# A change to a kernel

A Trainium2 kernel in raw Bass. Each change is traced through the code before it is run; then its result is given, and at the end why.

## The inputs

From the reference program:

~~~python
kernel_name = 'mk_adaln_d1_jaxref_r8_610ca8'
~~~

The reference program's inputs, by name, type and shape:

~~~text
L0_attn_hidden_states: float32 [1, 1024, 512]
L0_attn_scales_q: float32 [4, 4096]
L0_attn_scales_k: float32 [4, 1024]
L0_attn_scales_v: float32 [4, 1024]
L0_attn_scales_o: float32 [32, 512]
L0_attn_qw_q: int32 [512, 4096]
L0_attn_qw_k: int32 [512, 1024]
L0_attn_qw_v: int32 [512, 1024]
L0_attn_qw_o: int32 [4096, 512]
L0_ffn_W_gate: float16 [1792, 512]
L0_ffn_W_up: float16 [1792, 512]
L0_ffn_W_down: float16 [512, 1792]
L0_c: float32 [1, 512]
L0_wmod: float32 [512, 3072]
~~~

## The kernel

This version passes the check below. Parts that the changes do not touch are left out, as marked.

~~~python
from contextlib import ExitStack
import concourse.bass as bass
from concourse import mybir
ALU = mybir.AluOpType
ACT = mybir.ActivationFunctionType
AX = mybir.AxisListType
F32 = mybir.dt.float32
F32R = mybir.dt.float32r
BF16 = mybir.dt.bfloat16
F16 = mybir.dt.float16
I32 = mybir.dt.int32
P = 128
S, H = 1024, 512
NH, NKV, HD = 32, 8, 128
HPG = NH // NKV
M = 1792
KT = H // P
ST = S // P
QB = 512
NB = S // QB
TPB = QB // P
UNITS = NB * HPG
TILES = UNITS * TPB
JOBS = 2 + 2 * HPG
JWK, JWV, JWQ, JWO = 0, 1, 2, 2 + HPG
SCALE = float(HD) ** -0.5
EPS = 1e-5
ZERO = 8.0
MT = M // P
NSMALL = 256
def f32(ap):
    return ap.bitcast(F32)
class Allocator:
    def __init__(self, nc, ctx):
        self.nc, self.ctx = nc, ctx
    def sbuf(self, name, shape, dt=F32):
        return self.ctx.enter_context(self.nc.sbuf_tensor(name, shape, dt))
    def psum(self, name, shape, dt=F32):
        return self.ctx.enter_context(self.nc.psum_tensor(name, shape, dt))
    def sem(self, name):
        return self.ctx.enter_context(self.nc.semaphore(name))
def normalise_phase(nc, tag, x_dram, x_sb, wmod_dram, c_dram, ident, hT_hi, hT_lo):
    ctx = ExitStack()
    with ctx:
# ... lines 45 to 55 left out
        mod_loaded, silu_done, mod_ready, mod_copied = (sem(n) for n in ("mod_loaded", "silu_done", "mod_ready",
                                                                         "mod_copied"))
        x_loaded = [sem(f"x_loaded{b}") for b in range(NB)]
        stats_done, aggr_done, var_done, std_done, rstd_done, xn_done = (
            sem(n) for n in ("stats_done", "aggr_done", "var_done", "std_done", "rstd_done", "xn_done"))
# ... lines 61 to 63 left out
        def _(sp):
            if x_sb is None:
                for b in range(NB):
                    sp.dma_start(x[:, b * TPB:(b + 1) * TPB, :],
                                 x_dram[b * QB:(b + 1) * QB, :].rearrange("(t p) n -> p t n", p=P))\
                        .then_inc(x_loaded[b], 16)
        @block.gpsimd
        def _(pool):
            pool.dma_start(c_col[:, :], c_dram).then_inc(mod_loaded, 16)
            pool.dma_start(wmod[:, :, :], wmod_dram.rearrange("(t p) n -> p t n", p=P)).then_inc(mod_loaded, 16)
        @block.vector
        def _(dve):
            for b in range(NB):
                tiles = range(b * TPB, (b + 1) * TPB)
                if x_sb is None:
                    dve.wait_ge(x_loaded[b], 16)
                for i in tiles:
                    dve.bn_stats(stats[:, i, :], x[:, i, :]).then_inc(stats_done, 1)
                for i in tiles:
                    dve.wait_ge(stats_done, i + 1)
                    dve.bn_aggr(mv[:, i, :], stats[:, i, :]).then_inc(aggr_done, 1)
                half = slice(b * TPB, (b + 1) * TPB)
                dve.wait_ge(aggr_done, (b + 1) * TPB)
                dve.tensor_scalar(std[:, half], mv[:, half, 1], EPS, None, ALU.add).then_inc(var_done, 1)
                dve.wait_ge(std_done, b + 1)
                dve.reciprocal(rstd[:, half], std[:, half]).then_inc(rstd_done, 1)
                dve.wait_ge(rstd_done, b + 1)
                for i in tiles:
                    dve.tensor_scalar(xn[:, i, :], x[:, i, :], mv[:, i, 0:1], rstd[:, i:i + 1],
                                      ALU.subtract, ALU.mult).then_inc(xn_done, 1)
            dve.wait_ge(mod_ready, 1)
            dve.tensor_copy(mod[:, :], ps_mod[:, 0:2 * KT]).then_inc(mod_copied, 1)
            dve.tensor_scalar(scale1[:, :], ps_mod[:, KT:2 * KT], 1.0, None, ALU.add).then_inc(mod_copied, 1)
            for n in range(NB * KT):
                b, kt = n // KT, n % KT
                c = slice(b * QB, (b + 1) * QB)
                dve.wait_ge(hi_done, n + 1)
                dve.tensor_tensor(hT_lo[:, kt, c], z[:, n % 2, :], f32(hT_hi[:, kt, c]),
                                  ALU.subtract).then_inc(lo_done, 1)
        @block.scalar
        def _(act):
            for b in range(NB):
                half = slice(b * TPB, (b + 1) * TPB)
                act.wait_ge(var_done, b + 1)
                act.activation(std[:, half], std[:, half], ACT.Sqrt).then_inc(std_done, 1)
            act.wait_ge(mod_loaded, 32)
            act.activation(c_silu[:, :], c_col[:, :], ACT.Silu).then_inc(silu_done, 1)
            act.wait_ge(mod_copied, 2)
            for n in range(NB * KT):
                b, kt = n // KT, n % KT
                act.wait_ge(turned, n + 1)
                if n >= 2:
                    act.wait_ge(lo_done, n - 1)
                act.activation(z[:, n % 2, :], ps_t[:, n % 2, :], ACT.Identity, bias=mod[:, kt:kt + 1],
                               scale=scale1[:, kt:kt + 1]).then_inc(modulated, 1)
                act.wait_ge(modulated, n + 1)
                act.copy(hT_hi[:, kt, b * QB:(b + 1) * QB], z[:, n % 2, :]).then_inc(hi_done, 1)
        @block.tensor
        def _(pe):
            pe.wait_ge(silu_done, 1)
            for j in range(2 * KT):
                for kt in range(KT):
                    mm = pe.matmul(ps_mod[:, j:j + 1], wmod[:, kt, j * P:(j + 1) * P], c_silu[:, kt:kt + 1],
                                   start=(kt == 0), stop=(kt == KT - 1))
            mm.then_inc(mod_ready, 1)
            for n in range(NB * KT):
                b, kt = n // KT, n % KT
                if kt == 0:
                    pe.wait_ge(xn_done, (b + 1) * TPB)
                if n >= 2:
                    pe.wait_ge(modulated, n - 1)
                for t in range(TPB):
                    mm = pe.transpose(ps_t[:, n % 2, t * P:(t + 1) * P], xn[:, b * TPB + t, kt * P:(kt + 1) * P],
                                      ident[:, :])
                mm.then_inc(turned, 1)
def chunks_of(n):
    b, t = n // (HPG * TPB), n % TPB
    first = n if b == 0 else HPG * TPB + 2 * (n - HPG * TPB)
    width = b * TPB + t + 1
    return [(first + k, TPB * k, min(TPB, width - TPB * k)) for k in range(b + 1)]
CHUNKS = HPG * TPB * 3
def attention_phase(nc, hT_hi, hT_lo, acc, ident, identb, maskb, wjobs, sjobs, cos_dram, sin_dram, r_scratch):
    ctx = ExitStack()
    with ctx:
# ... lines 148 to 150 left out
        kT_hi, kT_lo = sbuf("kT_hi", [P, S], F32R), sbuf("kT_lo", [P, S], F32R)
        v_hi, v_lo = sbuf("v_hi", [P, ST, HD], F32R), sbuf("v_lo", [P, ST, HD], F32R)
        wk_hi, wk_lo = sbuf("wk_hi", [P, KT, HD], F32R), sbuf("wk_lo", [P, KT, HD], F32R)
        wv_hi, wv_lo = sbuf("wv_hi", [P, KT, HD], F32R), sbuf("wv_lo", [P, KT, HD], F32R)
        wq_hi = [sbuf(f"wq_hi{h}", [P, KT, HD], F32R) for h in range(HPG)]
        wq_lo = [sbuf(f"wq_lo{h}", [P, KT, HD], F32R) for h in range(HPG)]
        wo_hi = [sbuf(f"wo_hi{h}", [P, H], F32R) for h in range(HPG)]
        wo_lo = [sbuf(f"wo_lo{h}", [P, H], F32R) for h in range(HPG)]
        w_int, w_scale = sbuf("w_int", [P, 2, H], I32), sbuf("w_scale", [P, 2, H])
        w_full = sbuf("w_full", [P, 2, H])
# ... lines 161 to 164 left out
        vT = probs[:, 0, :]
        roped_k = sbuf("roped_k", [P, NB, QB])
        pT_hi, pT_lo = sbuf("pT_hi", [P, ST, QB], F32R), sbuf("pT_lo", [P, ST, QB], F32R)
        ctx_hi, ctx_lo = sbuf("ctx_hi", [P, HPG, QB], F32R), sbuf("ctx_lo", [P, HPG, QB], F32R)
        ctx_full = sbuf("ctx_full", [P, QB])
        r_spread = sbuf("r_spread", [P, 2, QB])
# ... lines 171 to 174 left out
        SCORES = [ps[:, 0:2, :].rearrange("p a n -> p (a n)"), ps[:, 2:4, :].rearrange("p a n -> p (a n)")]
        TURN, CTX, PROJ = [ps[:, 4, :], ps[:, 5, :]], ps[:, 6, :], ps[:, 7, :]
        tables_loaded = sem("tables_loaded")
        w_loaded = [sem("w_loaded0"), sem("w_loaded1")]
        w_dequant, w_hi_done, w_lo_done = sem("w_dequant"), sem("w_hi_done"), sem("w_lo_done")
        k_proj, k_swapped, k_cos, k_sin, k_roped, k_hi_done, k_lo_done = (
            sem(n) for n in ("k_proj", "k_swapped", "k_cos", "k_sin", "k_roped", "k_hi_done", "k_lo_done"))
        v_proj, v_copied, v_turned, v_hi_done, v_lo_done = (
            sem(n) for n in ("v_proj", "v_copied", "v_turned", "v_hi_done", "v_lo_done"))
        q_proj, q_swapped, q_cos, q_sin, q_roped, q_hi_done, q_lo_done = (
            sem(n) for n in ("q_proj", "q_swapped", "q_cos", "q_sin", "q_roped", "q_hi_done", "q_lo_done"))
        scores_ready, max_ready, probs_ready = sem("scores_ready"), sem("max_ready"), sem("probs_ready")
        turn_ready, turn_hi, turn_lo = sem("turn_ready"), sem("turn_hi"), sem("turn_lo")
        recip_ready, r_stored, r_loaded = sem("recip_ready"), sem("r_stored"), sem("r_loaded")
        ctx_ready, ctx_scaled, ctx_hi_done, ctx_lo_done = (
            sem(n) for n in ("ctx_ready", "ctx_scaled", "ctx_hi_done", "ctx_lo_done"))
        out_ready, out_added = sem("out_ready"), sem("out_added")
        block = ctx.enter_context(nc.Block())
        OUT_AT = (HPG + 1, 0)
        OUT_SLOTS = ((0, 1), (0, 2), (1, 0), (1, 1))
        def over_groups(eng, body):
            body(0, True, False)
            with eng.Fori(1, NKV - 1) as g:
                body(g, False, False)
            body(NKV - 1, False, True)
        JOBS_IN = ([], [], [JWO], [JWO + 1, JWO + 2], [JWO + 3, JWQ], [JWK, JWQ + 1], [JWV, JWQ + 2], [JWQ + 3])
        AHEAD = JWO
        def jobs_in(g, u, last):
            before = sum(len(x) for x in JOBS_IN[:u])
            jobs = []
            for i, k in enumerate(JOBS_IN[u]):
                if k >= JWO:
                    jobs.append((g, k, AHEAD + g * JOBS + before + i, (before + i) % 2))
                elif not last:
                    jobs.append((g + 1, k, AHEAD + g * JOBS + before + i, (before + i) % 2))
            return jobs
        def all_jobs(g, last):
            return [j for u in range(UNITS) for j in jobs_in(g, u, last)]
        def out_tile(g, u, t, first):
            for b, start in enumerate(OUT_AT):
                if (u - start, t) in OUT_SLOTS and not (b == 1 and first):
                    i = OUT_SLOTS.index((u - start, t))
                    return b, i, g * ST + i - (TPB if b == 1 else 0)
            return None
        def q_quarters(u, t, last):
            if last and u + 2 >= UNITS:
                return []
            if u in OUT_AT:
                return {3: [0, 1, 2, 3]}.get(t, [])
            if u - 1 in OUT_AT:
                return {2: [0, 1], 3: [2, 3]}.get(t, [])
            return {1: [0], 2: [1, 2], 3: [3]}.get(t, [])
        def ctx_split_slot(u):
            return (u + 2, 2) if u == HPG else (u + 2, 0)
        def w_parts(k):
            if k == JWK:
                hi, lo = wk_hi, wk_lo
            elif k == JWV:
                hi, lo = wv_hi, wv_lo
            elif k < JWO:
                hi, lo = wq_hi[k - JWQ], wq_lo[k - JWQ]
            else:
                return wo_hi[k - JWO][:, :], wo_lo[k - JWO][:, :]
            return hi[:, :, :].rearrange("p t n -> p (t n)"), lo[:, :, :].rearrange("p t n -> p (t n)")
        def turned_parts(n, j0, nj):
            b, t = n // (HPG * TPB), n % TPB
            at = j0 + TPB * (1 - b)
            return pT_hi[:, at:at + nj, t * P:(t + 1) * P], pT_lo[:, at:at + nj, t * P:(t + 1) * P]
        def chunk(bank, nj):
            return TURN[bank][:, 0:nj * P].rearrange("p (j q) -> p j q", q=P)
        KEYS, VALUES = [ps[:, 0, :], ps[:, 1, :]], [ps[:, 2, :], ps[:, 3, :]]
        VTURN = ps[:, 4:6, :].rearrange("p a n -> p (a n)")
        @block.sync
        def _(sp):
            def load_job(g, k, slot):
                sp.dma_start(w_int[:, slot, :], wjobs[g, k]).then_inc(w_loaded[slot], 16)
                sp.dma_start(w_scale[:, slot, :], sjobs[g, k].partition_broadcast(P)).then_inc(w_loaded[slot], 16)
            def spread_recip(g, u, loads):
                sp.wait_ge(recip_ready, g * UNITS + u + 1)
                sp.dma_start(r_scratch[u % 2].rearrange("(t p) -> p t", p=P), row_recip[:, u % 2, :],
                             allow_slow_non_contiguous=True).then_inc(r_stored, 16)
                for job in loads:
                    load_job(*job)
                sp.wait_ge(r_stored, (g * UNITS + u + 1) * 16)
                sp.dma_start(r_spread[:, u % 2, :], r_scratch[u % 2].partition_broadcast(P)).then_inc(r_loaded, 16)
            for k in range(AHEAD):
                if k >= 2:
                    sp.wait_ge(w_dequant, k - 1)
                load_job(0, k, k % 2)
                if k == 1:
                    sp.dma_start(cosT[:, :], cos_dram).then_inc(tables_loaded, 16)
                    sp.dma_start(sinT[:, :], sin_dram).then_inc(tables_loaded, 16)
            for g, k, number, slot in all_jobs(0, False)[:2]:
                sp.wait_ge(w_dequant, number - 1)
                load_job(g, k, slot)
            def body(g, first, last):
                jobs = [(x[0], x[1]) for x in all_jobs(g, last)[2:]]
                if not last:
                    jobs += [(g + 1, JWO), (g + 1, JWO + 1)]
                for u in range(UNITS):
                    done = jobs_in(g, u, last)
                    loads = [(*jobs.pop(0), x[3]) for x in done if jobs]
                    spread_recip(g, u, loads)
            over_groups(sp, body)
        @block.gpsimd
        def _(pool):
            pool.memset(f32(pT_hi[:, 5, 0:P]), 0.0)
            pool.memset(f32(pT_lo[:, 5, 0:P]), 0.0)
            pool.memset(f32(pT_hi[:, 7, 2 * P:3 * P]), 0.0)
            pool.memset(f32(pT_lo[:, 7, 2 * P:3 * P]), 0.0).then_inc(ctx_lo_done, 1)
            def w_lo(number, k, slot):
                hi, lo = w_parts(k)
                pool.wait_ge(w_hi_done, number + 1)
                pool.tensor_tensor(lo, w_full[:, slot, :], f32(hi), ALU.subtract).then_inc(w_lo_done, 1)
            def q_add(unit):
                pool.wait_ge(q_sin, unit + 1)
                pool.tensor_tensor(roped[:, :], cosed[:, :], sined[:, :], ALU.add).then_inc(q_roped, 1)
            def ctx_lo_part(g, u):
                pool.wait_ge(ctx_hi_done, g * UNITS + u + 1)
                pool.tensor_tensor(ctx_lo[:, u % HPG, :], ctx_full[:, :], f32(ctx_hi[:, u % HPG, :]),
                                   ALU.subtract).then_inc(ctx_lo_done, 1)
            for k in range(AHEAD):
                w_lo(k, k, k % 2)
            q_add(0)
            def body(g, first, last):
                for u in range(UNITS):
                    if not (last and u == UNITS - 1):
                        if not (isinstance(g, int) and g == 0 and u == 0):
                            pool.wait_ge(q_lo_done, g * UNITS + u + 1)
                        else:
                            pool.wait_ge(q_lo_done, 1)
                        q_add(g * UNITS + u + 1)
                    for t in (0, 2):
                        for w in range(UNITS):
                            if ctx_split_slot(w) == (u, t):
                                ctx_lo_part(g, w)
                        if t == 0:
                            for _, k, number, slot in jobs_in(g, u, last):
                                w_lo(number, k, slot)
                ctx_lo_part(g, UNITS - 2)
                ctx_lo_part(g, UNITS - 1)
            over_groups(pool, body)
        @block.scalar
        def _(act):
            def w_hi(number, k, slot):
                act.wait_ge(w_dequant, number + 1)
                act.copy(w_parts(k)[0], w_full[:, slot, :]).then_inc(w_hi_done, 1)
            def swap_halves(src):
                act.copy(swapped[0:64, :], src[64:128, :])
                return act.copy(swapped[64:128, :], src[0:64, :])
            def q_swap(unit, src):
                act.wait_ge(q_proj, unit + 1)
                swap_halves(src).then_inc(q_swapped, 1)
            def q_hi(unit, u):
                act.wait_ge(q_roped, unit + 1)
                act.copy(qT_hi[:, u % 2, :], roped[:, :]).then_inc(q_hi_done, 1)
            def turn(g, n):
                for c, j0, nj in chunks_of(n):
                    act.wait_ge(turn_ready, g * CHUNKS + c + 1)
                    act.copy(turned_parts(n, j0, nj)[0], chunk(c % 2, nj)).then_inc(turn_hi, 1)
            def ctx_hi_part(g, u):
                act.wait_ge(ctx_scaled, g * UNITS + u + 1)
                if u == HPG:
                    act.wait_ge(out_ready, g * ST + TPB)
                act.copy(ctx_hi[:, u % HPG, :], ctx_full[:, :]).then_inc(ctx_hi_done, 1)
            def k_swap(g, half):
                act.wait_ge(k_proj, g * NB + half + 1)
                if half:
                    act.wait_ge(k_sin, g * NB + half)
                swap_halves(KEYS[half]).then_inc(k_swapped, 1)
            def k_hi(g, half):
                act.wait_ge(k_roped, g * NB + half + 1)
                act.copy(kT_hi[:, half * QB:(half + 1) * QB], roped_k[:, half, :]).then_inc(k_hi_done, 1)
            def v_copy(g, half):
                act.wait_ge(v_proj, g * NB + half + 1)
                act.copy(vT[:, half * QB:(half + 1) * QB], VALUES[half]).then_inc(v_copied, 1)
            def v_hi_part(g):
                act.wait_ge(v_turned, g + 1)
                act.copy(v_hi[:, :, :].rearrange("p t d -> p (t d)"), VTURN).then_inc(v_hi_done, 1)
# ... lines 354 to 357 left out
            k_swap(0, 1)
            k_hi(0, 1)
            v_copy(0, 0)
            v_copy(0, 1)
            q_swap(0, CTX)
            v_hi_part(0)
            q_hi(0, 0)
            def body(g, first, last):
                for n in range(TILES):
                    u, t = n // TPB, n % TPB
                    width = (u // HPG * TPB + t + 1) * P
                    act.wait_ge(max_ready, g * TILES + n + 1)
                    act.activation(probs[:, n % 2, 0:width], SCORES[n % 2][:, 0:width], ACT.Exp,
                                   bias=neg_max[:, n % 2:n % 2 + 1], scale=-1.0,
                                   accum_out=row_sum[:, u % 2, t:t + 1]).then_inc(probs_ready, 1)
                    more = not (last and u == UNITS - 1)
                    if t == 0 and more:
                        q_swap(g * UNITS + u + 1, PROJ)
                    for w in range(UNITS):
                        if ctx_split_slot(w) == (u, t):
                            ctx_hi_part(g, w)
                    if t == 1 and more:
                        q_hi(g * UNITS + u + 1, u + 1)
                    jobs = jobs_in(g, u, last)
                    if 2 <= t < 2 + len(jobs):
                        _, k, number, slot = jobs[t - 2]
                        w_hi(number, k, slot)
                    if n:
                        turn(g, n - 1)
                ctx_hi_part(g, UNITS - 2)
                if not last:
                    k_swap(g + 1, 0)
                    k_swap(g + 1, 1)
                    k_hi(g + 1, 0)
                    k_hi(g + 1, 1)
                turn(g, TILES - 1)
                if not last:
                    v_copy(g + 1, 0)
                    v_copy(g + 1, 1)
                ctx_hi_part(g, UNITS - 1)
                if not last:
                    v_hi_part(g + 1)
            over_groups(act, body)
        @block.vector
        def _(dve):
            def dequant(g, k, number, slot, count):
                dve.wait_ge(w_loaded[slot], count * 32)
                if not (isinstance(number, int) and number < 2):
                    dve.wait_ge(w_lo_done, number - 1)
                dve.scalar_tensor_tensor(out=w_full[:, slot, :], in0=w_int[:, slot, :], scalar=-ZERO,
                                         in1=w_scale[:, slot, :], op0=ALU.add, op1=ALU.mult).then_inc(w_dequant, 1)
            def q_rope(unit, u, src, first=False):
                c = slice(u // HPG * QB, (u // HPG + 1) * QB)
                dve.wait_ge(q_swapped, unit + 1)
                if not first:
                    dve.wait_ge(q_roped, unit)
                dve.scalar_tensor_tensor(out=cosed[:, :], in0=src, scalar=-SCALE, in1=cosT[:, c],
                                         op0=ALU.mult, op1=ALU.mult).then_inc(q_cos, 1)
                dve.scalar_tensor_tensor(out=sined[:, :], in0=swapped[:, :], scalar=-SCALE, in1=sinT[:, c],
                                         op0=ALU.mult, op1=ALU.mult).then_inc(q_sin, 1)
            def q_lo_part(unit, u):
                dve.wait_ge(q_hi_done, unit + 1)
                dve.tensor_tensor(qT_lo[:, u % 2, :], roped[:, :], f32(qT_hi[:, u % 2, :]),
                                  ALU.subtract).then_inc(q_lo_done, 1)
            def k_rope(g, half):
                c = slice(half * QB, (half + 1) * QB)
                i = g * NB + half + 1
                dve.wait_ge(k_swapped, i)
                dve.tensor_tensor(roped_k[:, half, :], KEYS[half], cosT[:, c], ALU.mult).then_inc(k_cos, 1)
                if not isinstance(g, int) or g:
                    dve.wait_ge(q_roped, g * UNITS + 1)
                dve.tensor_tensor(sined[:, :], swapped[:, :], sinT[:, c], ALU.mult).then_inc(k_sin, 1)
                dve.wait_ge(k_cos, i)
                dve.wait_ge(k_sin, i)
                dve.tensor_tensor(roped_k[:, half, :], roped_k[:, half, :], sined[:, :], ALU.add).then_inc(k_roped, 1)
                dve.wait_ge(k_roped, i)
            def k_lo_part(g, half):
                c = slice(half * QB, (half + 1) * QB)
                dve.wait_ge(k_hi_done, g * NB + half + 1)
                dve.tensor_tensor(kT_lo[:, c], roped_k[:, half, :], f32(kT_hi[:, c]), ALU.subtract).then_inc(k_lo_done, 1)
            def v_lo_part(g):
                dve.wait_ge(v_hi_done, g + 1)
                dve.tensor_tensor(v_lo[:, :, :].rearrange("p t d -> p (t d)"), VTURN,
                                  f32(v_hi[:, :, :].rearrange("p t d -> p (t d)")), ALU.subtract).then_inc(v_lo_done, 1)
            def turn(g, n):
                for c, j0, nj in chunks_of(n):
                    hi, lo = turned_parts(n, j0, nj)
                    dve.wait_ge(turn_hi, g * CHUNKS + c + 1)
                    dve.tensor_tensor(lo, chunk(c % 2, nj), f32(hi), ALU.subtract).then_inc(turn_lo, 1)
            def recip(g, u):
                dve.wait_ge(probs_ready, g * TILES + (u + 1) * TPB)
                dve.reciprocal(row_recip[:, u % 2, :], row_sum[:, u % 2, :]).then_inc(recip_ready, 1)
            def ctx_scale(g, u):
                dve.wait_ge(ctx_ready, g * UNITS + u + 1)
                dve.wait_ge(r_loaded, (g * UNITS + u + 1) * 16)
                dve.wait_ge(ctx_lo_done, g * UNITS + u + 1)
                dve.tensor_tensor(ctx_full[:, :], CTX, r_spread[:, u % 2, :], ALU.mult).then_inc(ctx_scaled, 1)
            def out_add(number, tile, src):
                dve.wait_ge(out_ready, number + 1)
                dve.tensor_tensor(acc[:, tile, :], src, acc[:, tile, :], ALU.add).then_inc(out_added, 1)
            dve.memset(acc[:, :, :], 0.0).then_inc(out_added, 1)
            dve.wait_ge(out_added, 1)
            for k in range(AHEAD):
                dequant(0, k, k, k % 2, k // 2 + 1)
            dve.wait_ge(tables_loaded, 32)
            for half in range(NB):
                k_rope(0, half)
                k_lo_part(0, half)
            q_rope(0, 0, CTX, first=True)
            v_lo_part(0)
            q_lo_part(0, 0)
            def body(g, first, last):
                pending = None
                for n in range(TILES):
                    u, t = n // TPB, n % TPB
                    width = (u // HPG * TPB + t + 1) * P
                    more = not (last and u == UNITS - 1)
                    if t == 0 and u:
                        recip(g, u - 1)
                    dve.wait_ge(scores_ready, g * TILES + n + 1)
                    dve.tensor_reduce(neg_max[:, n % 2:n % 2 + 1], SCORES[n % 2][:, 0:width], AX.X,
                                      ALU.min).then_inc(max_ready, 1)
                    if pending is not None:
                        b, i, number = pending
                        out_add(number, b * TPB + i, PROJ)
                    pending = out_tile(g, u, t, first)
                    if t == 0 and more:
                        q_rope(g * UNITS + u + 1, (u + 1) % UNITS, PROJ)
                    if t == 2 and more:
                        q_lo_part(g * UNITS + u + 1, u + 1)
                    jobs = jobs_in(g, u, last)
                    if 1 <= t < 1 + len(jobs):
                        gj, k, number, slot = jobs[t - 1]
                        before = sum(len(x) for x in JOBS_IN[:u]) + t - 1
                        dequant(gj, k, number, slot, AHEAD // 2 + g * (JOBS // 2) + before // 2 + 1)
                    if t == 3 and u:
                        ctx_scale(g, u - 1)
                    if n:
                        turn(g, n - 1)
                recip(g, UNITS - 1)
                if not last:
                    k_rope(g + 1, 0)
                    k_rope(g + 1, 1)
                    k_lo_part(g + 1, 0)
                    k_lo_part(g + 1, 1)
                turn(g, TILES - 1)
                ctx_scale(g, UNITS - 1)
                if not last:
                    v_lo_part(g + 1)
                else:
                    for i in range(TPB):
                        out_add(NKV * ST - TPB + i, TPB + i, ps[:, i, :])
            over_groups(dve, body)
        @block.tensor
        def _(pe):
            def projected(out, w_hi, w_lo, b, tiles=range(KT)):
                c = slice(b * QB, (b + 1) * QB)
                for kt in tiles:
                    pe.matmul(out, w_hi[:, kt, :], hT_hi[:, kt, c], start=(kt == 0), stop=False)
                    pe.matmul(out, w_hi[:, kt, :], hT_lo[:, kt, c], start=False, stop=False)
                    mm = pe.matmul(out, w_lo[:, kt, :], hT_hi[:, kt, c], start=False, stop=(kt == KT - 1))
                return mm
            def scores(g, n):
                u, t = n // TPB, n % TPB
                i = (u // HPG) * TPB + t
                out = SCORES[n % 2]
                if t == 0:
                    pe.wait_ge(q_lo_done, g * UNITS + u + 1)
                if n == 0:
                    pe.wait_ge(k_lo_done, (g + 1) * NB)
                elif n >= 2:
                    pe.wait_ge(probs_ready, g * TILES + n - 1)
                width = (i + 1) * P
                q = slice(t * P, (t + 1) * P)
                for c0 in range(0, width, 512):
                    c = slice(c0, c0 + max(NSMALL, min(512, width - c0)))
                    pe.matmul(out[:, c], qT_hi[:, u % 2, q], kT_hi[:, c], start=True, stop=False)
                    pe.matmul(out[:, c], qT_hi[:, u % 2, q], kT_lo[:, c], start=False, stop=False)
                    pe.matmul(out[:, c], qT_lo[:, u % 2, q], kT_hi[:, c], start=False, stop=(c0 + 512 < width))
                pe.matmul(out[:, i * P:(i + 1) * P], identb, maskb, start=False, stop=True).then_inc(scores_ready, 1)
            def turn(g, n):
                pe.wait_ge(probs_ready, g * TILES + n + 1)
                for c, j0, nj in chunks_of(n):
                    if c >= 2:
                        pe.wait_ge(turn_lo, g * CHUNKS + c - 1)
                    else:
                        pe.wait_ge(v_lo_done, g + 1)
                    for j in range(nj):
                        mm = pe.transpose(TURN[c % 2][:, j * P:(j + 1) * P],
                                          probs[:, n % 2, (j0 + j) * P:(j0 + j + 1) * P], ident[:, :])
                    mm.then_inc(turn_ready, 1)
            def times_v(g, u, side):
                b = u // HPG
                last_chunk = chunks_of(u * TPB + 2 * side + 1)[-1][0]
                pe.wait_ge(turn_lo, g * CHUNKS + last_chunk + 1)
                if side == 0 and not (isinstance(g, int) and g == 0 and u == 0):
                    pe.wait_ge(ctx_scaled, g * UNITS + u)
                c = slice(side * 2 * P, (side + 1) * 2 * P)
                tiles = b * TPB + 2 * side + 2
                for j in range(tiles):
                    at = j + TPB * (1 - b)
                    pe.matmul(CTX[:, c], v_hi[:, j, :], pT_hi[:, at, c], start=(j == 0), stop=False)
                    pe.matmul(CTX[:, c], v_hi[:, j, :], pT_lo[:, at, c], start=False, stop=False)
                    mm = pe.matmul(CTX[:, c], v_lo[:, j, :], pT_hi[:, at, c], start=False, stop=(j == tiles - 1))
                if side == 1:
                    mm.then_inc(ctx_ready, 1)
            def project_out(tt, out):
                q = slice(tt * P, (tt + 1) * P)
                for h in range(HPG):
                    pe.matmul(out, ctx_hi[:, h, q], wo_hi[h][:, :], start=(h == 0), stop=False)
                    pe.matmul(out, ctx_hi[:, h, q], wo_lo[h][:, :], start=False, stop=False)
                    mm = pe.matmul(out, ctx_lo[:, h, q], wo_hi[h][:, :], start=False, stop=(h == HPG - 1))
                mm.then_inc(out_ready, 1)
            def keys(g):
                for half in range(NB):
                    projected(KEYS[half], wk_hi, wk_lo, half).then_inc(k_proj, 1)
            def values(g):
                for half in range(NB):
                    projected(VALUES[half], wv_hi, wv_lo, half).then_inc(v_proj, 1)
            def turn_values(g):
                pe.wait_ge(v_copied, (g + 1) * NB)
                for j in range(ST):
                    mm = pe.transpose(VTURN[:, j * P:(j + 1) * P], vT[:, j * P:(j + 1) * P], ident[:, :])
                mm.then_inc(v_turned, 1)
            pe.wait_ge(ctx_lo_done, 1)
            pe.wait_ge(w_lo_done, 1)
            keys(0)
            pe.wait_ge(w_lo_done, 2)
            values(0)
            pe.wait_ge(w_lo_done, 3)
            projected(CTX, wq_hi[0], wq_lo[0], 0).then_inc(q_proj, 1)
            pe.wait_ge(w_lo_done, 4)
            projected(PROJ, wq_hi[1], wq_lo[1], 0).then_inc(q_proj, 1)
            turn_values(0)
            pe.wait_ge(w_lo_done, AHEAD)
            scores(0, 0)
            def body(g, first, last):
                for n in range(TILES):
                    u, t = n // TPB, n % TPB
                    if n + 1 < TILES:
                        scores(g, n + 1)
                    elif not last:
                        pe.wait_ge(probs_ready, g * TILES + n)
                        keys(g + 1)
                    if u and t < 2:
                        times_v(g, u - 1, t)
                    tile = out_tile(g, u, t, first)
                    if tile is not None:
                        b, i, number = tile
                        if i == 0:
                            pe.wait_ge(ctx_lo_done, 1 + (g * UNITS + HPG if b == 0 else g * UNITS))
                            pe.wait_ge(q_cos, g * UNITS + u + 2)
                        elif i == 2:
                            pe.wait_ge(q_cos, g * UNITS + u + 2)
                        else:
                            pe.wait_ge(out_added, 1 + number)
                        project_out(i, PROJ)
                    quarters = q_quarters(u, t, last)
                    if quarters:
                        if quarters[0] == 0:
                            w = (u + 2) % UNITS
                            behind = [x for x in range(u * TPB, n) if out_tile(g, x // TPB, x % TPB, first)]
                            if behind:
                                x = behind[-1]
                                pe.wait_ge(out_added, 2 + out_tile(g, x // TPB, x % TPB, first)[2])
                            else:
                                pe.wait_ge(q_cos, g * UNITS + u + 2)
                            if u + 2 >= UNITS:
                                k = JWQ + w % HPG
                                number = [x[2] for x in all_jobs(g, last) if x[1] == k][0]
                                pe.wait_ge(w_lo_done, number + 1)
                        mm = projected(PROJ, wq_hi[w % HPG], wq_lo[w % HPG], w // HPG, quarters)
                        if quarters[-1] == KT - 1:
                            mm.then_inc(q_proj, 1)
                    turn(g, n)
                if not last:
                    pe.wait_ge(probs_ready, (g + 1) * TILES)
                    values(g + 1)
                times_v(g, UNITS - 1, 0)
                times_v(g, UNITS - 1, 1)
                if not last:
                    pe.wait_ge(turn_lo, (g + 1) * CHUNKS)
                    turn_values(g + 1)
                    scores(g + 1, 0)
                else:
                    pe.wait_ge(ctx_lo_done, 1 + NKV * UNITS)
                    for i in range(TPB):
                        project_out(i, ps[:, i, :])
            over_groups(pe, body)
def residual_phase(nc, tag, acc, gate, x_dram):
    ctx = ExitStack()
    with ctx:
        al = Allocator(nc, ctx)
        xin = al.sbuf(tag + "xin", [P, ST, H])
        x_loaded, scaled, added = al.sem(tag + "x_loaded"), al.sem(tag + "scaled"), al.sem(tag + "added")
        block = ctx.enter_context(nc.Block())
        @block.sync
        def _(sp):
            sp.dma_start(xin[:, :, :], x_dram.rearrange("(t p) n -> p t n", p=P)).then_inc(x_loaded, 16)
        @block.vector
        def _(dve):
            for i in range(ST):
                dve.tensor_tensor(acc[:, i, :], acc[:, i, :], gate, ALU.mult).then_inc(scaled, 1)
                if i == 0:
                    dve.wait_ge(x_loaded, 16)
                dve.wait_ge(scaled, i + 1)
                dve.tensor_tensor(acc[:, i, :], acc[:, i, :], xin[:, i, :], ALU.add).then_inc(added, 1)
            dve.wait_ge(added, ST)
def gate_phase(nc, gates, wga_dram, wgb_dram, c_dram):
    ctx = ExitStack()
    with ctx:
# ... lines 669 to 676 left out
        def _(sp):
            sp.dma_start(c_col[:, :], c_dram).then_inc(loaded, 16)
            for i, w in enumerate((wga_dram, wgb_dram)):
                sp.dma_start(wgate[:, :, i * H:(i + 1) * H], w.rearrange("(t p) n -> p t n", p=P)).then_inc(loaded, 16)
        @block.scalar
        def _(act):
            act.wait_ge(loaded, 48)
            act.activation(c_silu[:, :], c_col[:, :], ACT.Silu).then_inc(silu_done, 1)
        @block.tensor
        def _(pe):
            pe.wait_ge(silu_done, 1)
            for i in range(2):
                for kt in range(KT):
                    mm = pe.matmul(ps_g[:, i, :], c_silu[:, kt:kt + 1].to_broadcast([P, P]),
                                   wgate[:, kt, i * H:(i + 1) * H], start=(kt == 0), stop=(kt == KT - 1))
            mm.then_inc(ready, 1)
        @block.vector
        def _(dve):
            dve.wait_ge(ready, 1)
            dve.tensor_scalar(sign[:, :, :], ps_g[:, :, :], 0.0, 2.0, ALU.is_ge, ALU.mult).then_inc(step, 1)
            dve.tensor_scalar(mag[:, :, :], ps_g[:, :, :], -1.0, None, ALU.mult).then_inc(step, 1)
            dve.wait_ge(step, 2)
            dve.tensor_tensor(mag[:, :, :], mag[:, :, :], ps_g[:, :, :], ALU.max).then_inc(step, 1)
            dve.wait_ge(step, 3)
            dve.tensor_scalar(mag[:, :, :], mag[:, :, :], 0.25, None, ALU.max).then_inc(step, 1)
            dve.wait_ge(step, 4)
            dve.scalar_tensor_tensor(out=gates[:, :, :], in0=sign[:, :, :], scalar=-1.0, in1=mag[:, :, :],
                                     op0=ALU.add, op1=ALU.mult).then_inc(step, 1)
            dve.wait_ge(step, 5)
def ffn_phase(nc, hT_hi, hT_lo, x, gate, ffn_dram, out_dram):
    ctx = ExitStack()
    with ctx:
# ... lines 709 to 723 left out
        PAIRS = MT // 2
        def over_steps(eng, body, first=0, after=None):
            for b in range(NB):
                for i in range(first):
                    for s in range(2):
                        body(b, i, s)
                with eng.Fori(first, PAIRS - 1) as i:
                    for s in range(2):
                        body(b, i, s)
                for s in range(2):
                    body(b, PAIRS - 1, s)
                if after is not None:
                    after(b)
        @block.sync
        def _(sp):
            for s in range(2):
                sp.dma_start(raw[:, s, :], ffn_dram[s]).then_inc(loaded[s], 16)
            def body(b, i, s):
                if isinstance(i, int):
                    if b == NB - 1:
                        return
                    i_next = 0
                else:
                    i_next = i + 1
                sp.wait_ge(down_cast, b * MT + i * 2 + s + 1)
                sp.dma_start(raw[:, s, :], ffn_dram[i_next * 2 + s]).then_inc(loaded[s], 16)
            over_steps(sp, body)
            for b in range(NB):
                sp.wait_ge(added, (b + 1) * TPB)
                sp.dma_start(out_dram[b * QB:(b + 1) * QB, :].rearrange("(t p) n -> p t n", p=P),
                             x[:, b * TPB:(b + 1) * TPB, :]).then_inc(stored, 16)
            sp.wait_ge(stored, 16 * NB)
        @block.scalar
        def _(act):
            def body(b, i, s):
                m = b * MT + i * 2 + s
                act.wait_ge(gate_up, m + 1)
                act.activation(gated[:, s, :], ps[:, 2 * s, :], ACT.Silu).then_inc(silued, 1)
                act.wait_ge(product, m + 1)
                act.copy(mid_hi[s][:, :], mid[:, s, :]).then_inc(hi_done, 1)
            over_steps(act, body)
        @block.vector
        def _(dve):
            def cast_gu(count, s):
                dve.wait_ge(loaded[s], count * 16)
                dve.tensor_copy(w_gu[s][:, :, :].rearrange("p a n -> p (a n)"), raw[:, s, 0:2 * H]).then_inc(gu_cast, 1)
            def cast_down(s):
                dve.tensor_copy(w_down[s][:, :], raw[:, s, 2 * H:3 * H]).then_inc(down_cast, 1)
            def body(b, i, s):
                m = b * MT + i * 2 + s
                end = isinstance(i, int) and i == PAIRS - 1 and b == NB - 1
                dve.wait_ge(silued, m + 1)
                dve.tensor_tensor(mid[:, s, :], gated[:, s, :], ps[:, 2 * s + 1, :], ALU.mult).then_inc(product, 1)
                if not end:
                    cast_gu(b * PAIRS + i + 2, s)
                if not (end and s == 1):
                    if not (isinstance(m, int) and m == 0):
                        dve.wait_ge(down, m)
                    cast_down(1 - s)
                dve.wait_ge(hi_done, m + 1)
                dve.tensor_tensor(mid_lo[s][:, :], mid[:, s, :], f32(mid_hi[s][:, :]), ALU.subtract).then_inc(lo_done, 1)
            def after(b):
                dve.wait_ge(down, (b + 1) * MT)
                for t in range(TPB):
                    i = b * TPB + t
                    dve.tensor_tensor(fin[:, t, :], ps[:, 4 + t, :], gate, ALU.mult).then_inc(scaled, 1)
                    dve.wait_ge(scaled, i + 1)
                    dve.tensor_tensor(x[:, i, :], x[:, i, :], fin[:, t, :], ALU.add).then_inc(added, 1)
            cast_gu(1, 0)
            cast_gu(1, 1)
            cast_down(0)
            over_steps(dve, body, first=1, after=after)
        @block.tensor
        def _(pe):
            def project(b, i, s):
                m = b * MT + i * 2 + s
                pe.wait_ge(gu_cast, m + 1)
                if not (isinstance(i, int) and i == 0 and b == 0):
                    pe.wait_ge(product, m - 1)
                c = slice(b * QB, (b + 1) * QB)
                for a in range(2):
                    for kt in range(KT):
                        pe.matmul(ps[:, 2 * s + a, :], w_gu[s][:, a * KT + kt, :], hT_hi[:, kt, c],
                                  start=(kt == 0), stop=False)
                        mm = pe.matmul(ps[:, 2 * s + a, :], w_gu[s][:, a * KT + kt, :], hT_lo[:, kt, c],
                                       start=False, stop=(kt == KT - 1))
                mm.then_inc(gate_up, 1)
            def project_down(m, s, first=False, last=False):
                pe.wait_ge(lo_done, m + 1)
                for t in range(TPB):
                    q = slice(t * P, (t + 1) * P)
                    pe.matmul(ps[:, 4 + t, :], mid_hi[s][:, q], w_down[s][:, :], start=first, stop=False)
                    mm = pe.matmul(ps[:, 4 + t, :], mid_lo[s][:, q], w_down[s][:, :], start=False, stop=last)
                mm.then_inc(down, 1)
            def body(b, i, s):
                project(b, i, s)
                m = b * MT + i * 2 + s
                if isinstance(i, int) and i == 0 and s == 0:
                    return
                first = isinstance(i, int) and i == 0
                if first and b:
                    pe.wait_ge(added, b * TPB)
                project_down(m - 1, 1 - s, first=first)
            def after(b):
                project_down((b + 1) * MT - 1, 1, last=True)
            over_steps(pe, body, first=1, after=after)
# ... lines 830 to 840 left out
            def _(sp):
                sp.dma_start(ident[:, :], ident_dram).then_inc(consts_loaded, 16)
                sp.dma_start(masks[:, :, :], masks_dram).then_inc(consts_loaded, 16)
                sp.wait_ge(consts_loaded, 32)
# ... lines 845 to 851 left out
def kernel(L0_attn_hidden_states, L0_attn_scales_q, L0_attn_scales_k, L0_attn_scales_v, L0_attn_scales_o,
# ... lines 853 to 857 left out
    def by_head(w, heads):
        return w.reshape(-1, P, heads, HD).transpose(2, 1, 0, 3).reshape(heads, P, -1)
    def scale_by_head(s, heads):
        return s.reshape(KT, heads, HD).transpose(1, 0, 2).reshape(heads, H)
    def jobs(k, v, q, o):
        return np.ascontiguousarray(np.concatenate(
            [k[:, None], v[:, None], q.reshape(NKV, HPG, *q.shape[1:]), o.reshape(NKV, HPG, *o.shape[1:])], axis=1))
    def array(a):
        return np.asarray(a)
# ... lines 867 to 870 left out
    def ffn_side(w):
        return w.reshape(MT, P, KT, P).transpose(0, 3, 2, 1).reshape(MT, P, H)
# ... lines 873 to 886 left out
    aps = {n: nc.dram_tensor("in_" + n, a.shape, mybir.dt.from_np(a.dtype), kind="ExternalInput").ap()
           for n, a in arrays.items()}
    r_scratch = nc.dram_tensor("r_scratch", (2, QB), F32, kind="Internal").ap()
    out = nc.dram_tensor("out", (S, H), F32, kind="ExternalOutput").ap()
# ... lines 891 to 895 left out
~~~

## The check

Each version is built for the chip and then run in the instruction-level simulator with its race detector on. The run must end, and the outputs must be finite and agree with the reference within bounds. A version can fail by a data race, a semaphore race, a deadlock, NaN or inf, wrong values, a read of memory that it has not written, or a refusal by the build. The simulator fills memory that was never written with NaN and refuses most reads of bytes that still belong to an earlier tile.

## Change 1, to the kernel above

~~~diff
--- before.py
+++ after.py
@@ -304,13 +304,11 @@
                         else:
                             pool.wait_ge(q_lo_done, 1)
                         q_add(g * UNITS + u + 1)
-                    for t in (0, 2):
-                        for w in range(UNITS):
-                            if ctx_split_slot(w) == (u, t):
-                                ctx_lo_part(g, w)
-                        if t == 0:
-                            for _, k, number, slot in jobs_in(g, u, last):
-                                w_lo(number, k, slot)
+                    for w in range(UNITS):
+                        if ctx_split_slot(w)[0] == u:
+                            ctx_lo_part(g, w)
+                    for _, k, number, slot in jobs_in(g, u, last):
+                        w_lo(number, k, slot)
                 ctx_lo_part(g, UNITS - 2)
                 ctx_lo_part(g, UNITS - 1)
             over_groups(pool, body)
@@ -370,6 +368,8 @@
                     act.activation(probs[:, n % 2, 0:width], SCORES[n % 2][:, 0:width], ACT.Exp,
                                    bias=neg_max[:, n % 2:n % 2 + 1], scale=-1.0,
                                    accum_out=row_sum[:, u % 2, t:t + 1]).then_inc(probs_ready, 1)
+                    if n:
+                        turn(g, n - 1)
                     more = not (last and u == UNITS - 1)
                     if t == 0 and more:
                         q_swap(g * UNITS + u + 1, PROJ)
@@ -382,8 +382,6 @@
                     if 2 <= t < 2 + len(jobs):
                         _, k, number, slot = jobs[t - 2]
                         w_hi(number, k, slot)
-                    if n:
-                        turn(g, n - 1)
                 ctx_hi_part(g, UNITS - 2)
                 if not last:
                     k_swap(g + 1, 0)
@@ -394,9 +392,8 @@
                 if not last:
                     v_copy(g + 1, 0)
                     v_copy(g + 1, 1)
+                    v_hi_part(g + 1)
                 ctx_hi_part(g, UNITS - 1)
-                if not last:
-                    v_hi_part(g + 1)
             over_groups(act, body)
         @block.vector
         def _(dve):
@@ -477,6 +474,8 @@
                     dve.wait_ge(scores_ready, g * TILES + n + 1)
                     dve.tensor_reduce(neg_max[:, n % 2:n % 2 + 1], SCORES[n % 2][:, 0:width], AX.X,
                                       ALU.min).then_inc(max_ready, 1)
+                    if n:
+                        turn(g, n - 1)
                     if pending is not None:
                         b, i, number = pending
                         out_add(number, b * TPB + i, PROJ)
@@ -492,8 +491,6 @@
                         dequant(gj, k, number, slot, AHEAD // 2 + g * (JOBS // 2) + before // 2 + 1)
                     if t == 3 and u:
                         ctx_scale(g, u - 1)
-                    if n:
-                        turn(g, n - 1)
                 recip(g, UNITS - 1)
                 if not last:
                     k_rope(g + 1, 0)
@@ -501,10 +498,10 @@
                     k_lo_part(g + 1, 0)
                     k_lo_part(g + 1, 1)
                 turn(g, TILES - 1)
-                ctx_scale(g, UNITS - 1)
                 if not last:
                     v_lo_part(g + 1)
-                else:
+                ctx_scale(g, UNITS - 1)
+                if last:
                     for i in range(TPB):
                         out_add(NKV * ST - TPB + i, TPB + i, ps[:, i, :])
             over_groups(dve, body)
@@ -634,10 +631,11 @@
                     pe.wait_ge(probs_ready, (g + 1) * TILES)
                     values(g + 1)
                 times_v(g, UNITS - 1, 0)
-                times_v(g, UNITS - 1, 1)
                 if not last:
                     pe.wait_ge(turn_lo, (g + 1) * CHUNKS)
                     turn_values(g + 1)
+                times_v(g, UNITS - 1, 1)
+                if not last:
                     scores(g + 1, 0)
                 else:
                     pe.wait_ge(ctx_lo_done, 1 + NKV * UNITS)
~~~

### Trace

1. Diff inventory, in order.
 - GpSimd body: slots t=0 and t=2 merge, so every `ctx_lo_part` of unit u runs before that unit's `w_lo` jobs (ctx_lo, w lo buffers, ctx_lo_done, w_lo_done).
 - ScalarE body: `turn(g, n - 1)` moves from the end of the tile to right after Exp (pT_hi, turn_hi, banks 4 and 5).
 - ScalarE tail: `v_hi_part(g + 1)` moves before `ctx_hi_part(g, UNITS - 1)` (v_hi, v_hi_done, v_turned).
 - VectorE body: `turn(g, n - 1)` moves right after the reduce (pT_lo, turn_lo).
 - VectorE tail: `v_lo_part(g + 1)` moves before `ctx_scale(g, UNITS - 1)` (v_lo, ctx_full); the last group's branch is rewritten as `if last`.
 - TensorE tail: `times_v(g, UNITS - 1, 1)` moves after the wait on turn_lo and `turn_values(g + 1)` (banks 4, 5, 6; v_turned, ctx_ready).

2. GpSimd. `ctx_split_slot` gives (u+2, 0) except w=4, which gives (6, 2). Only u=6 changes: `ctx_lo_part(g, 4)` now precedes `w_lo` for JWV and JWQ+2. Can it stall? It needs ctx_hi_done g*8+5, made by ScalarE at u=6, t=2, which waits for ctx_scaled g*8+5 (VectorE, u=5, t=3) and out_ready g*8+4 (TensorE slots (5,1), (5,2), (6,0), (6,1)). None of these needs a u=6 `w_lo`. The u=6 dequants on VectorE wait for `w_lo_done, number - 1`, which covers at most the second job of u=5, already done by GpSimd. The next user, the u=7 dequant of JWQ+3, waits for JWV's low part; GpSimd gets there after tile (6,2). No cycle.

3. ScalarE and VectorE turns. Tile n on VectorE: reduce n needs scores(n), issued in TensorE iteration n-1. `turn(g, n-1)` then needs turn_hi from ScalarE, which needs max_ready n (already given by the reduce) and turn_ready for tile n-1, raised at the end of TensorE iteration n-1. Could TensorE iteration n-1 be waiting for something now placed behind that turn?
 - First trip, n=1: TensorE iteration 0 does scores(1), then turn(0). For g=0 `out_tile` at u=0 gives None, because the b=1 tiles are skipped on `first`. Chunk 0 needs v_lo_done 1, given in the prologue.
 - Middle trip, n=22 (u=5, t=2): TensorE iteration 21 did `project_out(0)` after `q_cos` g*8+7, which VectorE raised in tile 20. Iteration 22's `project_out(1)` waits for out_added from VectorE tile 22, behind turn(21), which iteration 21 already supplied.
 - Iteration 24's i=2 waits for q_cos of tile 24, behind turn(23); TensorE's turn(23) was in iteration 23. This holds too.
 - Last trip, n=31: quarters at u=7, t=3 need JWQ+1's w_lo (a u=5 job). Supplied.
 
4. Inside a turn with three chunks, TensorE chunk c waits `turn_lo, g * CHUNKS + c - 1`, so it runs two chunks ahead at most. ScalarE and VectorE drain chunk by chunk in the same order. Does ScalarE overwrite pT_hi that `times_v(g, u-1, ...)` still reads? turn_ready for tile 4u comes after `times_v(g, u-1, 0)` on TensorE, and tile 4u+2 after side 1. The Trainium skill's TensorE page states that matmuls start and complete in program order, so turn_ready covers those reads. The moved position changes nothing here.

5. Other ScalarE and VectorE neighbours. `q_swap` waits for q_proj and reads PROJ; `q_rope` waits for q_swapped; `out_add` waits for out_ready, and TensorE waits for out_added or q_cos before writing bank 7 again. All those semaphores are unchanged, so later placement behind a turn only delays them.

6. Group tail, progress. TensorE: keys(g+1) in iteration 31, turn(31), wait probs_ready (g+1)*32, values(g+1), side 0 of unit 7, wait turn_lo (g+1)*24... CHUNKS = 4*4*3 = 48, so the figure is (g+1)*48. VectorE reaches it through `turn(g, TILES - 1)` with no dependence on side 1. Then `turn_values(g + 1)` waits v_copied (g+2)*2, given by ScalarE after turn(31) and v_proj. ScalarE's `ctx_hi_part(g, 6)` needs ctx_scaled g*8+7, raised by VectorE at (7, 3). Then side 1, ctx_ready, ctx_scale, `ctx_hi_part(g, 7)`. VectorE's `ctx_scale(g, 7)` sits behind `v_lo_part(g + 1)`, which needs v_hi_done, which needs v_turned, which TensorE has raised. The tail advances without a cycle.

7. Group tail, memory. Who still reads v_hi when it is rewritten? The write is `act.copy(v_hi[:, :, :]..., VTURN)` behind `act.wait_ge(v_turned, g + 1)` called with g+1. The increment is on the last transpose of `turn_values(g + 1)`. In the old order both sides of `times_v(g, 7, ...)` preceded that transpose, so v_turned meant all reads of group g's values were complete. Now side 1 follows it:
 `pe.matmul(CTX[:, c], v_hi[:, j, :], pT_hi[:, at, c], ...)`, j = 0 to 7, three matmuls each, 24 in all, with v_hi and v_lo of group g.

8. Does another wait close it? For g=0: v_turned reaches 2 at the transpose. TensorE goes on to side 1, whose waits are only turn_lo (satisfied); `ctx_scaled` is waited for only when side is 0. ScalarE wakes on v_turned 2, having done v_copy, and has no wait on ctx_ready or anything after side 1; its `ctx_hi_part(g, 7)`, which did carry ctx_scaled, is now after the copy and could not guard it. So the 1024-column copy into v_hi and the 24 matmul reads of it are unordered in both directions: TensorE does not wait for v_hi_done either.

9. v_lo likewise: `v_lo_part(g + 1)` waits only for v_hi_done g+2, then writes v_lo while side 1 reads `v_lo[:, j, :]`. The old `ctx_scale(g, 7)` ahead of it waited for ctx_ready, which covered side 1; it now comes later. A second unordered pair.

10. PSUM banks of the tail: VTURN is banks 4 and 5, side 1 writes bank 6 only, and ScalarE reads 4 and 5. No bank is shared. scores(g+1, 0) into banks 0 and 1 stays after side 1, with k_lo_done awaited. For the last group none of the v moves apply and the order is side 0, side 1, project_out as before.

11. Weighing. The turn and GpSimd moves hold. The tail has a certain lack of ordering in v_hi, met first at the end of group 0 and repeated in every non-last group, with v_lo after it. Depending on timing, unit 7's last two query tiles would also mix group g+1's values, giving finite wrong numbers, but the race detector meets the unordered access first. Forecast: a data race on v_hi between ScalarE's copy and TensorE's `times_v(0, 7, 1)`.

Verdict before the run: it fails with a data race (chance of passing: 2 in 100).

### Result

The version failed with a data race.

~~~text
RaceCondition: Single-core race (core 0)
WRITE(v_hi) without proper synchronization with prior op READ(v_hi) which is PE instruction #882, but this WRITE is only synchronized with PE instructions through #880.
Prior Instruction I-4024 :  PE Matmult out=[dt.float32@ps_set+3328:[[4096, 128], [1, 256]]] in=[dt.float32r@pT_lo_set+256:[[4096, 128], [1, 256]], dt.float32r@v_hi_set:[[1024, 128], [1, 128]]] start_tensor_calc=False stop_tensor_calc=False tile_size=(128, 128) tile_position=(0, 0) 
Current Instruction I-1094 : ACT TensorCopy wait:S[v_turned]>=2 out=[dt.float32r@v_hi_set:[[1024, 128], [1, 1024]]] in=[dt.float32@ps_set+2048:[[4096, 128], [1, 1024]]]  update:S[v_hi_done]++1
~~~

## Trying a fix

Steps 7 and 8 found it: ACT's write of `v_hi` waits `S[v_turned]>=2`, covering PE only through #880, while #882 is a side-1 read. Side 1 must precede `turn_values`; this also orders step 9's `v_lo` and keeps the ScalarE and VectorE reordering.

~~~diff
--- before.py
+++ after.py
@@ -632,9 +632,8 @@
                     values(g + 1)
                 times_v(g, UNITS - 1, 0)
+                times_v(g, UNITS - 1, 1)
                 if not last:
                     pe.wait_ge(turn_lo, (g + 1) * CHUNKS)
                     turn_values(g + 1)
-                times_v(g, UNITS - 1, 1)
-                if not last:
                     scores(g + 1, 0)
                 else:
~~~

With side 1 issued before the last transpose, `v_turned` covers every old read of `v_hi` and `v_lo`, and `v_hi_done` carries that to VectorE. Side 1 needs only `turn_lo`, so no cycle appears. `ctx_scale` after `v_lo_part` still waits for `ctx_ready`, and the next side 0 waits for `ctx_scaled`. The remaining risk is a hidden fault in the kept turn or GpSimd moves, whose waits and counts appear intact. Chance of passing: 93 in 100.

The patched version passed the check.

The run confirms that the race on `v_hi` is gone and that the kept moves pass beside it; the patched version was not run on a chip. The patch cures the fault and gives up one part: side 1 no longer follows `turn_values`. The try's "Side 1 must precede `turn_values`" is too strict, for the code shows another place, not run: keep the TensorE order and put `ctx_hi_part(g, UNITS - 1)` ahead of `v_hi_part`, and `ctx_scale` ahead of `v_lo_part`.

## Why change 1 failed

The rule, from the code and the message, is that an increment covers only what completes before it. The Trainium skill's TensorE page adds that matmuls complete in program order. Before the change, side 1 was issued ahead of the last transpose, so `v_turned` covered its reads.

A chip would be exposed too (not run): the skill's overview page says the engines run in parallel and synchronize only through semaphores, so group 1's values could enter group 0's products.

The trace in hindsight. The forecast was right. Steps 7 and 8 decided it: `v_turned` no longer follows side 1, and no other wait ahead of the copy covers side 1.

Step 4, "a turn with three chunks", is false: `range(b + 1)` gives one chunk for b = 0 and two for b = 1, and 16*1 + 16*2 is the 48 of `CHUNKS`. Step 6 first wrote "(g+1)*24" and corrected it there to 48. Step 8's "24 matmul reads" of `v_hi` is false: of the three matmuls per j, two read `v_hi` and one reads `v_lo`, so 16 read `v_hi` and 8 read `v_lo`. The race does not depend on that count. Step 10's "into banks 0 and 1" is too wide: `scores(g + 1, 0)` has a `width` of 128, so it writes only the first 256 columns of `SCORES[0]`, all in bank 0.

Step 9's second fault, `v_lo`, is real by the code but no run shows it. The patched version does not have it: `v_lo_part` waits for `v_hi_done`, which now comes after side 1. No step rested on left-out lines.

To carry over. When work on one engine is moved past the instruction that raises a semaphore, list every waiter on that semaphore and every buffer it then overwrites, and check that the moved reads are still covered by some wait.
